# A change to a kernel

A Trainium2 kernel in raw Bass. Each change is traced through the code before it is run; then its result is given, and at the end why.

## The inputs

From the reference program:

~~~python
kernel_name = 'mk_recurrent_d1_jaxref_r8_b679c6'
~~~

The reference program's inputs, by name, type and shape:

~~~text
L0_attn_x: float32 [2, 2048, 128]
L0_attn_Wq: float32 [128, 1024]
L0_attn_Wk: float32 [128, 1024]
L0_attn_Wv: float32 [128, 1024]
L0_attn_Wb: float32 [128, 8]
L0_attn_Wa: float32 [128, 8]
L0_attn_Wo: float32 [1024, 128]
L0_attn_ln1_w: float32 [128]
L0_attn_ln1_b: float32 [128]
L0_attn_ln2_w: float32 [128]
L0_attn_ln2_b: float32 [128]
L0_attn_W1: float32 [128, 512]
L0_attn_b1: float32 [512]
L0_attn_W2: float32 [512, 128]
L0_attn_b2: float32 [128]
L0_ffn_gate_weight: float32 [32, 128]
L0_ffn_e_score_correction_bias: float32 [32]
L0_ffn_experts_gate_up: float32 [32, 128, 128]
L0_ffn_experts_down: float32 [32, 128, 64]
L0_ffn_shared_gate_w: float32 [128, 128]
L0_ffn_shared_up_w: float32 [128, 128]
L0_ffn_shared_down_w: float32 [128, 128]
~~~

## The kernel

This version passes the check below. Parts that the changes do not touch are left out, as marked.

~~~python
from contextlib import ExitStack
import numpy as np
import concourse.bass as bass
from concourse import mybir
ALU = mybir.AluOpType
ACT = mybir.ActivationFunctionType
F32 = mybir.dt.float32
BF16 = mybir.dt.bfloat16
I32 = mybir.dt.int32
AX_X = mybir.AxisListType.X
P = 128
HALF = 4
W4 = HALF * P
# ... lines 14 to 20 left out
CHUNK = 8
# ... lines 22 to 27 left out
def nth(i, part=1, of=1):
    return of * i + part
def build(nc, x, wqkv, wba, wo, ln1, ln2, w1, b1, w2, b2, gate_t, ecb, wd, sh_gu, sh_down,
          c_ident, c_incl, c_after, c_level, c_eye, c_restart, c_slot, out):
    B, T, D = x.shape
    H = wo.shape[1]
# ... lines 34 to 38 left out
    HALVES = H // HALF
    STEPS = T // P
    TILES = B * STEPS
    GROUPS = TILES * HALVES
    CHUNKS = TILES // CHUNK
    RH = max(1, TILES // RT)
    NT = min(RT, TILES)
# ... lines 46 to 60 left out
    NQ = NK * H
    NL = len(LEVELS)
    NZ = 2 * H
    with ExitStack() as ctx:
        def sb(name, shape, dt=F32):
            return ctx.enter_context(nc.sbuf_tensor(name, shape, dt))
        def ps(name):
            return ctx.enter_context(nc.psum_tensor(name, [P, W4], F32))
        def dram(name, shape, dt=F32):
            return nc.dram_tensor(name, shape, dt, kind="Internal").ap()
        wqkv_sb = sb("wqkv_sb", [P, 3, H * P])
        wba_sb = sb("wba_sb", [P, 2 * H])
        wo_sb = sb("wo_sb", [P, H, P])
# ... lines 74 to 84 left out
        incl = sb("incl", [P, P])
        after = sb("after", [P, P])
# ... lines 87 to 91 left out
        below = sb("below", [P, P], BF16)
        onesb = sb("onesb", [P, P], BF16)
        earlier = sb("earlier", [P, P], BF16)
        slot_ids = sb("slot_ids", [P, 2])
        xn = sb("xn", [P, TILES, P])
        stat = sb("stat", [P, TILES, 6])
        mv = sb("mv", [P, TILES, 2])
        r0 = sb("r0", [P, CHUNK])
        r1 = sb("r1", [P, TILES])
        r2 = sb("r2", [P, TILES])
        beta = sb("beta", [P, TILES, H])
        la = sb("la", [P, TILES, H])
# ... lines 104 to 109 stand in the diff
        place = [0]
        def here(n):
            at = place[0]
            place[0] += n
            assert place[0] <= REGION, place[0]
            return region[:, at:at + n]
        n0 = here(2 * CHUNK * P).rearrange("p (a j d) -> p a j d", a=2, j=CHUNK)
        xnT = here(CHUNK * P).rearrange("p (j d) -> p j d", j=CHUNK)
        nTc = here(CHUNK * P).rearrange("p (j d) -> p j d", j=CHUNK)
        place[0] = KEEP
        zm = here(CHUNK * NZ).rearrange("p (t z) -> p t z", t=CHUNK)
        ez = here(CHUNK * NZ).rearrange("p (t z) -> p t z", t=CHUNK)
        nz = here(CHUNK * H).rearrange("p (t z) -> p t z", t=CHUNK)
# ... lines 123 to 157 left out
        owner_dram = dram("owner_scratch", (P, 2), I32)
        xs_dram = dram("xs_scratch", (SLOTS * P, P))
        ys_dram = dram("ys_scratch", (SLOTS * P, P))
        sh_dram = dram("sh_scratch", (TILES, P, P))
        s_dram = dram("s_scratch", (TILES, P, P))
# ... lines 163 to 169 left out
        ey = here(2 * MB * P).rearrange("p (a j d) -> p a j d", a=2, j=MB)
        place[0] = 0
        gath = here(4 * (TOPK + 1) * P).rearrange("p (a k d) -> p a k d", a=4, k=TOPK + 1)
        xres = here(4 * P).rearrange("p (a d) -> p a d", a=4)
        sres = here(4 * P).rearrange("p (a d) -> p a d", a=4)
        mix = here(2 * P).rearrange("p (a d) -> p a d", a=2)
        gsil = here(2 * P).rearrange("p (a d) -> p a d", a=2)
        fy = here(P)
        fo = here(2 * P).rearrange("p (a d) -> p a d", a=2)
        shx = sb("shx", [P, 2, P])
        shh = sb("shh", [P, 2, P])
        shy = sb("shy", [P, 2, P])
# ... lines 182 to 188 stand in the diff
        kT = sb("kT", [P, 4, W4])
        qT = sb("qT", [P, W4])
        qgT = sb("qgT", [P, 4, W4])
        rhsD = sb("rhsD", [P, W4])
        expD = sb("expD", [P, W4])
        decay = sb("decay", [P, W4])
        MA = sb("MA", [P, 4, HALF, 2, P])
        blkM = sb("blkM", [NQ, BASE, BASE])
        blkT = sb("blkT", [NQ, 2, BASE, BASE])
        blkP = sb("blkP", [NQ, BASE, BASE])
        base = sb("base", [P, 2, HALVES, HALF, P])
        blocks_dram = dram("blocks_scratch", (NK, H, BASE, BASE))
        inverted_dram = dram("inverted_scratch", (NK, 2 * H, BASE * BASE))
        Wt = sb("Wt", [P, 2, W4])
        Tm = sb("Tm", [P, W4])
        Qm = sb("Qm", [P, W4])
        S = sb("S", [P, B, H, P])
        R = sb("R", [P, W4])
        U = sb("U", [P, W4])
        OT = sb("OT", [P, 2, W4])
# ... lines 209 to 220 left out
        psA = [ps("psA0"), ps("psA1")]
# ... lines 222 to 227 left out
        def sem(name):
            return ctx.enter_context(nc.semaphore(name))
# ... lines 230 to 234 left out
        x_in = [sem(f"x_in{k}") for k in range(CHUNKS)]
# ... lines 236 to 254 left out
        decays_ready = sem("decays_ready")
# ... lines 256 to 268 left out
        shares_ready = sem("shares_ready")
        zeros_ready = sem("zeros_ready")
        zeroed = sem("zeroed")
        scattered = sem("scattered")
        q_done = sem("q_done")
        k_done = sem("k_done")
        v_done = sem("v_done")
        q_ready = sem("q_ready")
        k_ready = sem("k_ready")
        v_ready = sem("v_ready")
        squares_ready = sem("squares_ready")
        sums_ready = sem("sums_ready")
# ... lines 281 to 290 stand in the diff
        rhsD_ready = sem("rhsD_ready")
        D_done = sem("D_done")
        expD_ready = sem("expD_ready")
        decay_ready = sem("decay_ready")
        products_done = sem("products_done")
        MA_ready = sem("MA_ready")
        diagonal_set = sem("diagonal_set")
        P_done = sem("P_done")
        Q_ready = sem("Q_ready")
        T_done = sem("T_done")
        W_done = sem("W_done")
        T_ready = sem("T_ready")
# ... lines 303 to 312 left out
        OT_done = sem("OT_done")
# ... lines 314 to 358 left out
        def heads(t, n=HALF):
            return t.rearrange("p (h d) -> p h d", h=n)
        def along(t, n):
            return t.unsqueeze(len(t.shape)).to_broadcast([*t.shape, n])
        def across(t, n):
            return t.unsqueeze(1).to_broadcast([t.shape[0], n, t.shape[1]])
        def tile(s):
            return s // 2
        def dec_of(j, s):
            h0_ = (s % 2) * HALF
            return dec[:, j, tile(s), h0_:h0_ + HALF]
        early = [(wba_sb, wba), (ln1_sb, ln1), (gate_sb, gate_t), (ident, c_ident), (incl, c_incl), (after, c_after)]
# ... lines 371 to 375 left out
        def alive(s, total=GROUPS):
            return 0 <= s < total
# ... lines 378 to 381 left out
            p = s - SH0
            return p if 0 <= p < TILES // 2 else None
        def finals_at(s):
            return [t for t in range(TILES) if fslot(t) == s]
        @block.sync
        def _(sp):
            def rows(t):
                step = (t // B) * P
                return slice(step, step + P)
            def load_nT(t):
                sp.wait_ge(nT_out, nth(t // CHUNK, 16, 16))
# ... lines 393 to 398 stand in the diff
                for k in range(NK):
                    c = slice(k * BASE, (k + 1) * BASE)
                    sp.dma_start(blocks_dram[k].rearrange("h j i -> j h i"),
                                 MA[c, r:r + 2, :, 0, c].rearrange("j g h i -> j (g h) i")).then_inc(blocks_out, 16)
                sp.wait_ge(blocks_out, nth(t, 16 * NK, 16 * NK))
                sp.dma_start(blkM[:].rearrange("q j i -> q (j i)"),
                             blocks_dram.rearrange("k h j i -> (k h) (j i)")).then_inc(blocks_in, 16)
            def inverses_in_place(t):
                sp.wait_ge(block_steps, nth(t, 2 * BASE, 2 * BASE))
                for a in range(2):
                    sp.dma_start(inverted_dram[:, a * H:(a + 1) * H, :],
# ... lines 410 to 413 left out
                for k in range(NK):
                    c = slice(k * BASE, (k + 1) * BASE)
# ... lines 416 to 470 left out
                sp.dma_start(nT_dram[c * CHUNK:(c + 1) * CHUNK].rearrange("j p d -> p j d"), nTc).then_inc(nT_out, 16)
            load_x(0)
            for dst, src in early:
                sp.dma_start(dst[:], src).then_inc(early_weights, 16)
            sp.dma_start(wqkv_sb[:], wqkv).then_inc(first_weights, 16)
            for c in range(1, CHUNKS):
                load_x(c)
            for dst, src in loads:
                sp.dma_start(dst[:], src).then_inc(weights, 16)
            sp.dma_start(b2_sb[:], b2.partition_broadcast(P)).then_inc(weights, 16)
            sp.dma_start(ecb_sb[:], ecb.partition_broadcast(P)).then_inc(weights, 16)
# ... lines 482 to 487 stand in the diff
                blocks = even and alive(t, TILES)
                ft = tile(s - LAGF)
                qa, qb = batches_at(s)
                pa, pb = batches_at(s - 1)
                na, nb = batches_at(s + 1)
                for f in finals_at(s - 2):
                    store(f)
                if blocks:
                    blocks_to_partitions(t)
                if pb is not None:
                    store_batch(pb)
# ... lines 499 to 505 left out
                if s + 1 < CHUNKS:
                    spill_nT(s + 1)
                if s == min(3, CHUNKS):
                    sp.wait_ge(n0_turned, CHUNKS)
                    sp.wait_ge(logits_done, CHUNKS)
                    sp.wait_ge(nT_out, 16 * CHUNKS)
                    sp.dma_start(restart, c_restart).then_inc(restart_in, 16)
                if s == SCAT0:
                    owners()
                if shared_at(s - 1) is not None:
                    store_shared(shared_at(s - 1))
                if nb is not None:
# ... lines 518 to 523 stand in the diff
                    load_again(f)
                if blocks:
                    inverses_in_place(t)
            for f in finals_at(NSLOTS - 2):
                store(f)
            for k in range(2):
                sp.wait_ge(y_out[k], 16 * TILES // 2)
        @block.tensor
        def _(pe):
            def chunk_T(c):
                pe.wait_ge(n0_ready, nth(c))
                if c:
                    pe.wait_ge(xnT_ready, nth(c - 1, 2, 2))
                    pe.wait_ge(nTc_ready, nth(c - 1, 2, 2))
                for j in range(CHUNK):
                    last = nc.tensor.transpose(psB[j // HALF][:, (j % HALF) * P:(j % HALF + 1) * P], xn[:, c * CHUNK + j, :], ident[:])
                last.then_inc(xn_turned, 1)
                for j in range(CHUNK):
                    last = nc.tensor.transpose(psC[j // HALF][:, (j % HALF) * P:(j % HALF + 1) * P], n0[:, c % 2, j, :], ident[:])
                last.then_inc(n0_turned, 1)
# ... lines 544 to 550 stand in the diff
                last.then_inc(logits_done, 1)
                pe.wait_ge(nTc_ready, nth(c, 2, 2))
                for j in range(CHUNK):
                    last = nc.tensor.matmul(bank[:, Z0 + j * NZ:Z0 + (j + 1) * NZ], nTc[:, j, :], wba_sb[:], start=True, stop=True)
                last.then_inc(z_done, 1)
            def cum(c):
                pe.wait_ge(logalpha_ready, nth(c))
                bank = psLM[c % 2]
                n = CHUNK * H
                rhs = la[:, c * CHUNK:(c + 1) * CHUNK, :].rearrange("p t h -> p (t h)")
# ... lines 561 to 567 stand in the diff
                nc.tensor.matmul(psM[:, 0:E], onesb[:], chosen[:, 17 + TILES - 1, :], start=False, stop=True).then_inc(counts_done, 1)
            def ranks(hh):
                if hh:
                    pe.wait_ge(ranks_taken, hh)
                else:
                    pe.wait_ge(counts_taken, 1)
                nc.tensor.matmul(psM[:, 0:NT * E], onesb[:], seenA[:, 16 + hh * NT:16 + (hh + 1) * NT, :].rearrange("p t e -> p (t e)"),
                                 start=True, stop=False)
                nc.tensor.matmul(psM[:, 0:NT * E], earlier[:], chosen[:, 17 + hh * NT:17 + (hh + 1) * NT, :].rearrange("p t e -> p (t e)"),
                                 start=False, stop=True).then_inc(ranks_done, 1)
            def begin():
                pe.wait_ge(early_weights, n_early)
# ... lines 580 to 584 left out
            def project(s, what, bank):
                half = s % 2
                return nc.tensor.matmul(psA[bank][:], nT[:, tile(s) % 4, :],
                                        wqkv_sb[:, what, half * W4:(half + 1) * W4], start=True, stop=True)
# ... lines 589 to 595 left out
                project(s, 1, 1).then_inc(k_done, 1)
            def project_v(s):
                pe.wait_ge(q_ready, nth(s))
                project(s, 2, 0).then_inc(v_done, 1)
            def turn_hat(which, bank):
                for h in range(HALF):
                    last = nc.tensor.transpose(psA[bank][:, h * P:(h + 1) * P], hat[:, which, h * P:(h + 1) * P], ident[:])
                return last
            def turn_kq(s):
                pe.wait_ge(hats_ready, nth(s, 1, 2))
                pe.wait_ge(k_ready, nth(s))
                turn_hat(0, 1).then_inc(k_turned, 1)
# ... lines 608 to 617 stand in the diff
                nc.tensor.matmul(psA[0][:], after[:], rhsD[:], start=True, stop=False)
                for h in range(HALF):
                    last = nc.tensor.matmul(psA[0][:, h * P:(h + 1) * P], identb[:], below[:], start=False,
                                            stop=h == HALF - 1)
                last.then_inc(D_done, 1)
            def products(s, part):
# ... lines 624 to 631 stand in the diff
                    nc.tensor.matmul(psA[part][:, j * 2 * P:j * 2 * P + P], kT[:, r, c], kT[:, r, c], start=True, stop=True)
                    last = nc.tensor.matmul(psA[part][:, j * 2 * P + P:(j + 1) * 2 * P], kT[:, r, c], qT[:, c], start=True, stop=True)
                last.then_inc(products_done, 1)
            def inv_P(s, l):
                if l:
                    pe.wait_ge(T_ready, nth(s, l, NL - 1))
                    pe.wait_ge(W_ready, nth(s, l, NL))
                else:
                    pe.wait_ge(base_ready, nth(tile(s), 16 * NK, 16 * NK))
                    if alive(s - 1):
                        pe.wait_ge(W_ready, nth(s - 1, NL, NL))
                for h in range(HALF):
                    c = slice(h * P, (h + 1) * P)
# ... lines 645 to 647 left out
            def inv_TW(s, l):
# ... lines 649 to 653 left out
                for h in range(HALF):
                    c = slice(h * P, (h + 1) * P)
                    last = nc.tensor.matmul(psB[1][:, c], W[h], Qm[:, c], start=True, stop=True)
                last.then_inc(T_done, 1)
                for h in range(HALF):
                    c = slice(h * P, (h + 1) * P)
# ... lines 660 to 687 left out
            def rec_U(s):
# ... lines 689 to 692 left out
                for h in range(HALF):
                    c = slice(h * P, (h + 1) * P)
                    last = nc.tensor.matmul(psC[1][:, c], Wt[:, s % 2, c], R[:, c], start=True, stop=True)
                last.then_inc(U_done, 1)
            def rec_out(s):
                pe.wait_ge(U_ready, nth(s))
                pe.wait_ge(qgT_ready, nth(s))
                r = s % 4
                for h in range(HALF):
                    hh = (s % 2) * HALF + h
                    c = slice(h * P, (h + 1) * P)
                    nc.tensor.matmul(psC[0][:, c], S[:, tile(s) % B, hh, :], qgT[:, r, c], start=True, stop=False)
                    last = nc.tensor.matmul(psC[0][:, c], U[:, c], MA[:, r, h, 1, :], start=False, stop=True)
                last.then_inc(OT_done, 1)
            def rec_dS(s):
                r = s % 4
                for h in range(HALF):
                    c = slice(h * P, (h + 1) * P)
# ... lines 711 to 761 left out
            def fin_x1(t):
# ... lines 763 to 765 left out
                for h in range(H):
                    gg = h // HALF
                    c = (h % HALF) * P
                    last = nc.tensor.matmul(psL[:, 256:384], OT[:, gg, c:c + P], wo_sb[:, h, :],
                                            start=(h == 0), stop=(h == H - 1))
# ... lines 771 to 787 left out
            for s in range(NSLOTS):
# ... lines 789 to 797 left out
                if s == min(2, CHUNKS):
# ... lines 799 to 803 left out
                if 1 <= s < CHUNKS:
                    chunk_z(s)
                if 2 <= s < CHUNKS + 1:
# ... lines 807 to 823 left out
                if s + 1 < CHUNKS:
# ... lines 825 to 842 left out
                    shared_hT(sp_)
                if qb is not None:
                    moe_T(qb)
                if b:
                    inv_TW(bs, 1)
                if c:
                    rec_out(cs)
                if qb is not None:
                    moe_G(qb)
                if c:
                    rec_dS(cs)
                if f:
# ... lines 855 to 862 stand in the diff
                    ranks(0)
                if a:
                    decays(s)
                if sp_ is not None:
                    shared_Y(sp_)
                if b:
                    last_W(bs)
                if qb is not None:
                    moe_Y(qb)
                if a:
                    products(s, 0)
                    products(s, 1)
# ... lines 875 to 878 left out
        def _(act):
# ... lines 880 to 890 left out
            def chunk_nT(c):
# ... lines 892 to 895 left out
                for k in range(2):
                    nc.scalar.activation(nTc[:, k * HALF:(k + 1) * HALF, :], heads(psC[k][:]), ACT.Identity,
                                         bias=ln1_sb[:, 1:2], scale=ln1_sb[:, 0:1]).then_inc(nTc_ready, 1)
            def begin():
# ... lines 900 to 905 left out
                if CHUNKS > 1:
# ... lines 907 to 909 left out
                for i in range(part * ZEROS // of, (part + 1) * ZEROS // of):
                    act.dma_start(xs_dram[i * ZR:(i + 1) * ZR, :].rearrange("(p n) d -> p (n d)", p=P), zeros).then_inc(zeroed, 16)
            def gate_exps(c):
                act.wait_ge(z_ready, nth(c, 3, 3))
                if c:
                    act.wait_ge(sigmoid_ready, nth(c - 1, 2, 2))
                nc.scalar.activation(ez, zm, ACT.Exp, scale=-1.0).then_inc(expz_ready, 1)
                act.wait_ge(clamped, nth(c))
                sc = scores[:, c * CHUNK:(c + 1) * CHUNK, :]
                nc.scalar.activation(sc, sc, ACT.Exp, scale=-1.0).then_inc(exps_ready, 1)
                act.wait_ge(sigmoid_ready, nth(c, 1, 2))
# ... lines 921 to 938 stand in the diff
                    act.wait_ge(kdec_ready, nth(s - 2))
                nc.scalar.activation(qk[:, p, 1, :], psA[1][:], ACT.Silu).then_inc(k_ready, 1)
            def squares(s):
                act.wait_ge(k_ready, nth(s))
                if alive(s - 1):
                    act.wait_ge(k_turned, nth(s - 1))
                    act.wait_ge(q_turned, nth(s - 1))
                nc.scalar.activation(qk2.rearrange("p a d -> p (a d)"), qk[:, s % 2].rearrange("p a d -> p (a d)"), ACT.Square).then_inc(squares_ready, 1)
            def silu_v(s):
                act.wait_ge(v_done, nth(s))
                if alive(s - 4):
                    act.wait_ge(R_ready, nth(s - 4))
                nc.scalar.activation(v[:, s % 4, :], psA[0][:], ACT.Silu).then_inc(v_ready, 1)
            def copy_kT(s):
                act.wait_ge(k_turned, nth(s))
# ... lines 954 to 964 stand in the diff
                act.wait_ge(D_done, nth(s))
                if alive(s - 1):
                    act.wait_ge(decay_ready, nth(s - 1))
                nc.scalar.activation(expD[:], psA[0][:], ACT.Exp, scale=-1.0).then_inc(expD_ready, 1)
            def inv_W(s, l):
                act.wait_ge(W_done, nth(s, l + 1, NL))
                nc.scalar.copy(Wt[:, s % 2, :], psB[0][:]).then_inc(W_ready, 1)
            def last_W(s):
                act.wait_ge(W_done, nth(s, NL, NL))
                nc.scalar.copy(heads(Wt[0:HP, s % 2, :])[:, :, HP:P],
                               psB[0][0:HP, HALF * HP:W4].rearrange("p (h d) -> p h d", h=HALF)).then_inc(W_ready, 1)
# ... lines 976 to 980 left out
            def rec_OT(s):
                act.wait_ge(OT_done, nth(s))
                if alive(s - 2):
                    act.wait_ge(x1_done, nth(tile(s - 2)))
                nc.scalar.copy(OT[:, s % 2, :], psC[0][:]).then_inc(OT_ready, 1)
            def moe_xT(q):
                act.wait_ge(xs_turned, nth(q))
                nc.scalar.copy(xsT.rearrange("p j d -> p (j d)"), psM[:]).then_inc(xsT_ready, 1)
            def moe_silu(q):
                act.wait_ge(gu_done, nth(q))
                nc.scalar.activation(sgl, heads(psM[:])[:, :, 0:I], ACT.Silu).then_inc(sgl_ready, 1)
            def moe_y(q):
# ... lines 993 to 995 left out
                nc.scalar.copy(ey[:, q % 2].rearrange("p j d -> p (j d)"), psM[:]).then_inc(ey_ready, 1)
            def shared_xT(p):
                act.wait_ge(shx_turned, nth(p))
                nc.scalar.copy(shx[:].rearrange("p j d -> p (j d)"), psM[:, 0:2 * P]).then_inc(shx_ready, 1)
# ... lines 1000 to 1002 left out
            def shared_y(p):
# ... lines 1004 to 1006 left out
                nc.scalar.copy(shy[:].rearrange("p j d -> p (j d)"), psM[:, 0:2 * P]).then_inc(shy_ready, 1)
# ... lines 1008 to 1020 left out
            for s in range(NSLOTS):
# ... lines 1022 to 1042 left out
                if s + 1 < CHUNKS:
# ... lines 1044 to 1048 left out
                if c:
                    rec_U(cs)
                if qa is not None:
                    moe_y(qa)
                if a:
                    copy_kT(s)
                if qb is not None:
                    moe_xT(qb)
                if b:
                    inv_W(bs, 1)
                if c:
                    rec_OT(cs)
# ... lines 1061 to 1067 stand in the diff
                if 2 <= s < CHUNKS + 1:
                    decay_exps(s - 1)
                if s + 2 < CHUNKS:
                    chunk_n0(s + 2)
                if s < 2:
                    zero_rows(s, 2)
                if sp_ is not None:
                    shared_y(sp_)
                if b:
                    last_W(bs)
                if f:
                    fin_gelu(ft)
# ... lines 1080 to 1082 left out
        def _(dve):
            def begin():
# ... lines 1085 to 1089 left out
                nc.vector.tensor_tensor(earlier[:], incl[:], ident[:], ALU.subtract)
                nc.vector.tensor_scalar(below[:], incl[:], -BIG, BIG, ALU.mult, ALU.add).then_inc(constants_ready, 2)
                chunk_stats(0)
                if CHUNKS > 1:
# ... lines 1094 to 1096 left out
                if CHUNKS > 1:
# ... lines 1098 to 1114 left out
            def chunk_xn(c):
                dve.wait_ge(rstd_ready, nth(c, 2, 6))
                for j in range(CHUNK):
                    t = c * CHUNK + j
                    nc.vector.tensor_scalar(xn[:, t, :], xn[:, t, :], mv[:, t, 0:1], r1[:, t:t + 1],
                                            ALU.subtract, ALU.mult).then_inc(xn_ready, 1)
            def chunk_xnT(c):
# ... lines 1122 to 1124 left out
                for k in range(2):
                    nc.vector.tensor_copy(xnT[:, k * HALF:(k + 1) * HALF, :], heads(psB[k][:])).then_inc(xnT_ready, 1)
            def chunk_clamp(c):
                bank = psLM[c % 2]
                zp = bank[:, Z0:Z0 + CHUNK * NZ].rearrange("p (t z) -> p t z", t=CHUNK)
# ... lines 1130 to 1133 left out
                nc.vector.tensor_scalar(nz, zp[:, :, H:NZ], -1.0, 0.0, ALU.mult, ALU.max).then_inc(z_ready, 1)
                nc.vector.tensor_scalar(zm[:, :, 0:H], zp[:, :, 0:H], -80.0, None, ALU.max).then_inc(z_ready, 1)
                dve.wait_ge(z_ready, nth(c, 2, 3))
                nc.vector.scalar_tensor_tensor(zm[:, :, H:NZ], nz, 2.0, zp[:, :, H:NZ], ALU.mult, ALU.add).then_inc(z_ready, 1)
                nc.vector.tensor_scalar(scores[:, c * CHUNK:(c + 1) * CHUNK, :].rearrange("p t e -> p (t e)"), bank[:, 0:Z0],
                                        -80.0, None, ALU.max).then_inc(clamped, 1)
            def gates(c):
# ... lines 1141 to 1143 left out
                nc.vector.reciprocal(beta[:, c * CHUNK:(c + 1) * CHUNK, :], ez[:, :, 0:H]).then_inc(sigmoid_ready, 1)
            def gates_end(c):
                dve.wait_ge(logz_ready, nth(c))
                ts = slice(c * CHUNK, (c + 1) * CHUNK)
                nc.vector.tensor_tensor(la[:, ts, :], la[:, ts, :], nz, ALU.add).then_inc(logalpha_ready, 1)
            def router():
# ... lines 1150 to 1154 left out
                def choose(val, thr, k, n, m, mask, dst):
# ... lines 1156 to 1162 left out
                    step(nc.vector.tensor_tensor_scan(run[:, 0:NT * n], mask, eq[:, 0:NT * n], 0.0, ALU.mult, ALU.add))
                    step(nc.vector.tensor_tensor(u, u, cnt.unsqueeze(2).to_broadcast([P, NT, n]), ALU.add))
                    step(nc.vector.scalar_tensor_tensor(u, u, k + 0.5, q, ALU.is_lt, ALU.mult))
                    step(nc.vector.tensor_tensor(dst, u, g, ALU.add))
                def groups_scored(hh):
# ... lines 1168 to 1170 left out
                    dve.wait_ge(exps_ready, (hh + 1) * CHUNKS // RH)
                    step(nc.vector.tensor_scalar(sc, sc, 1.0, None, ALU.add))
                    step(nc.vector.reciprocal(sc, sc))
                def groups_chosen(hh):
# ... lines 1175 to 1182 left out
                    step(nc.vector.tensor_tensor(grouped, grouped, gt_groups[:].unsqueeze(3).to_broadcast([P, NT, NG, EG]), ALU.mult))
                def experts_chosen(hh):
                    ts = slice(hh * NT, (hh + 1) * NT)
                    sc = scores[:, ts, :]
# ... lines 1187 to 1191 left out
                    step(nc.vector.tensor_tensor(sc, sc, mine, ALU.mult))
# ... lines 1193 to 1195 left out
                    step(nc.vector.scalar_tensor_tensor(sc, sc, SCALE, along(winv, E), ALU.mult, ALU.mult))
# ... lines 1197 to 1207 left out
                def laid_out():
# ... lines 1209 to 1213 left out
                    step(nc.vector.tensor_tensor_scan(upto, ones[:, 0:E], tiles_f, 0.0, ALU.mult, ALU.add))
                    step(nc.vector.tensor_tensor(first, upto, tiles_f, ALU.subtract))
                    step(nc.vector.tensor_scalar(first, first, float(P), 1.0, ALU.mult, ALU.add))
                    step(nc.vector.tensor_tensor(owner, across(upto, 2), along(slot_ids[:], E), ALU.is_le))
                    step(nc.vector.tensor_reduce(ownsum, owner, AX_X, ALU.add))
                    nc.vector.tensor_scalar(owner_i[:], ownsum, float(E - 1), None, ALU.min).then_inc(owner_ready, 1)
                def placed(hh):
                    ts = slice(hh * NT, (hh + 1) * NT)
                    dve.wait_ge(ranks_done, nth(hh))
                    pm = posm[:, ts, :]
                    step(nc.vector.tensor_tensor(pm, psM[:, 0:NT * E].rearrange("p (t e) -> p t e", t=NT), across(first, NT), ALU.add))
                    dve.sem_inc(ranks_taken, 1)
                    step(nc.vector.tensor_tensor(pm, pm, chosen[:, 17 + hh * NT:17 + (hh + 1) * NT, :], ALU.mult))
# ... lines 1227 to 1233 left out
            def shares(k):
                nc.vector.tensor_tensor(pick, posm, along(posk[:, :, k], E), ALU.is_equal).then_inc(shares_ready, 1)
                dve.wait_ge(shares_ready, nth(k, 1, 3))
                nc.vector.tensor_tensor(weighed, pick, scores, ALU.mult).then_inc(shares_ready, 1)
# ... lines 1238 to 1240 left out
            def block_rows(t, which):
# ... lines 1242 to 1247 left out
                        dve.wait_ge(inverted_out, nth(t - 1, 32, 32))
                    step(nc.vector.tensor_copy(blkT[:, 0], eye[:]), 1)
                for j in which:
                    rest, left = BASE - 1 - j, j + 1
                    step(nc.vector.tensor_tensor(
                        blkP[:, 0:rest, 0:left],
                        blkM[:, j, left:BASE].unsqueeze(2).to_broadcast([NQ, rest, left]),
                        blkT[:, 0, j, 0:left].unsqueeze(1).to_broadcast([NQ, rest, left]), ALU.mult), 2 * j + 2)
                    step(nc.vector.tensor_tensor(blkT[:, 0, left:BASE, 0:left], blkT[:, 0, left:BASE, 0:left],
                                                 blkP[:, 0:rest, 0:left], ALU.subtract), 2 * j + 3)
                if which[-1] == BASE - 2:
                    nc.vector.tensor_copy(blkT[:, 1], blkT[:, 0].rearrange("q i j -> q j i")).then_inc(block_steps, 1)
# ... lines 1260 to 1271 stand in the diff
                nc.vector.tensor_tensor(heads(hat[:, 1, :]), heads(qk[:, p, 0, :]), along(rn[:, 0, 0:HALF], P),
                                        ALU.mult).then_inc(hats_ready, 1)
            def copy_Tq(s):
# ... lines 1275 to 1280 stand in the diff
                dve.wait_ge(decay_ready, nth(s))
                if alive(s - 4):
                    dve.wait_ge(OT_done, nth(s - 4))
                for part in range(2):
                    dve.wait_ge(products_done, nth(s, part + 1, 2))
                    d = decay[:, part * 2 * P:(part + 1) * 2 * P].rearrange("p (h i) -> p h i", h=2)
                    nc.vector.tensor_tensor(
                        MA[:, r, 2 * part:2 * part + 2, :, :],
                        psA[part][:].rearrange("p (h a i) -> p h a i", h=2, a=2),
                        d.unsqueeze(2).to_broadcast([P, 2, 2, P]), ALU.mult).then_inc(MA_ready, 1)
            def inv_Q(s, l):
                dve.wait_ge(P_done, nth(s, l + 1, NL))
# ... lines 1293 to 1295 left out
                nc.vector.tensor_tensor(heads(Qm[:]), heads(psB[0][:]), across(level[:, l, :], HALF), ALU.mult).then_inc(Q_ready, 1)
# ... lines 1297 to 1299 left out
            def last_Q(s):
                dve.wait_ge(P_done, nth(s, NL, NL))
                nc.vector.tensor_scalar(Qm[HP:P, 0:W4 // 2], psB[0][HP:P, 0:W4 // 2], -1.0, None,
                                        ALU.mult).then_inc(Q_ready, 1)
            def rec_R(s):
                dve.wait_ge(KS_done, nth(s))
                if tile(s) % CHUNK == 0:
                    dve.wait_ge(decays_ready, nth(tile(s) // CHUNK, 2, 2))
                d = dec_of(0, s)
                for h in range(HALF):
                    c = slice(h * P, (h + 1) * P)
                    last = nc.vector.scalar_tensor_tensor(R[:, c], psC[0][:, c], d[:, h:h + 1],
                                                          v[:, s % 4, c], ALU.mult, ALU.subtract)
                last.then_inc(R_ready, 1)
            def rec_S(s):
# ... lines 1315 to 1317 left out
                d = dec_of(2, s)
                for h in range(HALF):
                    c = slice(h * P, (h + 1) * P)
                    st = S[:, tile(s) % B, (s % 2) * HALF + h, :]
                    last = nc.vector.scalar_tensor_tensor(st, st, d[:, h:h + 1], psC[1][:, c], ALU.mult, ALU.add)
                last.then_inc(S_ready, 1)
            def moe_h(q):
                dve.wait_ge(sgl_ready, nth(q))
                nc.vector.tensor_tensor(eh, heads(psM[:])[:, :, I:2 * I], sgl, ALU.mult).then_inc(eh_ready, 1)
# ... lines 1327 to 1329 left out
            def shared_h(p):
                dve.wait_ge(shs_ready, nth(p))
                nc.vector.tensor_tensor(shh[:], psM[:].rearrange("p (j d) -> p j d", j=2)[:, :, P:2 * P], shh[:], ALU.mult).then_inc(shh_ready, 1)
# ... lines 1333 to 1345 left out
            def fin_h0(t):
                dve.wait_ge(x1rstd_ready, nth(t, 2, 2))
                nc.vector.tensor_scalar(h0[:], x1[:], fmv[:, 0:1], frstd[:, 1:2], ALU.subtract, ALU.mult).then_inc(h0_ready, 1)
            def fin_hT(t):
                dve.wait_ge(h0_turned, nth(t))
                nc.vector.tensor_scalar(hT2[:], psL[:, 384:512], ln2_sb[:, 0:1], ln2_sb[:, 1:2], ALU.mult, ALU.add).then_inc(hT_ready, 1)
# ... lines 1352 to 1357 left out
            def fin_out(t):
# ... lines 1359 to 1361 left out
                nc.vector.tensor_tensor(fy, sres[:, t % 4, :], gsil[:, t % 2, :], ALU.mult).then_inc(y_ready, 1)
# ... lines 1363 to 1366 left out
            def mixing(t):
# ... lines 1368 to 1372 left out
                for k in range(TOPK):
                    nc.vector.scalar_tensor_tensor(m, gath[:, t % 4, k, :], share[:, k, t:t + 1],
                                                   m if k else gath[:, t % 4, TOPK, :], ALU.mult, ALU.add).then_inc(mixed, 1)
# ... lines 1376 to 1379 left out
            for s in range(NSLOTS):
# ... lines 1381 to 1392 left out
                if 2 <= s < CHUNKS + 1:
# ... lines 1394 to 1400 left out
                if 1 <= s < CHUNKS:
# ... lines 1402 to 1420 left out
                if s + 1 < CHUNKS:
                    chunk_xnT(s + 1)
                if s + 2 < CHUNKS:
# ... lines 1424 to 1456 left out
                if s + 2 < CHUNKS:
# ... lines 1458 to 1460 left out
                if 1 <= s < CHUNKS:
# ... lines 1462 to 1479 left out
        def _(pool):
            def begin():
                pool.wait_ge(constants_ready, 2)
                chunk_rsqrt(0)
                if CHUNKS > 1:
                    chunk_rsqrt(1)
            def chunk_rsqrt(c):
                ts = slice(c * CHUNK, (c + 1) * CHUNK)
                var = mv[:, ts, 1]
# ... lines 1489 to 1493 left out
                nc.gpsimd.tensor_tensor(r1[:, ts], r0[:], nhalf[:], ALU.pow).then_inc(rstd_ready, 1)
                pool.wait_ge(rstd_ready, nth(c, 2, 6))
                nc.gpsimd.tensor_tensor(r0[:], var, r1[:, ts], ALU.mult).then_inc(rstd_ready, 1)
                pool.wait_ge(rstd_ready, nth(c, 3, 6))
                nc.gpsimd.tensor_tensor(r0[:], r0[:], r1[:, ts], ALU.mult).then_inc(rstd_ready, 1)
# ... lines 1499 to 1501 left out
                nc.gpsimd.tensor_tensor(r2[:, ts], r0[:], nhalf[:], ALU.pow).then_inc(rstd_ready, 1)
# ... lines 1503 to 1517 left out
            def fin_rsqrt(t):
                pool.wait_ge(x1stats_ready, nth(t, 2, 2))
                pool.sem_inc(passed, 1)
                nc.gpsimd.tensor_scalar(frstd[:, 0:1], fmv[:, 1:2], EPS, None, ALU.add).then_inc(x1rstd_ready, 1)
                pool.wait_ge(x1rstd_ready, nth(t, 1, 2))
                nc.gpsimd.tensor_tensor(frstd[:, 1:2], frstd[:, 0:1], nhalf[:, 0:1], ALU.pow).then_inc(x1rstd_ready, 1)
            def norms(s):
                half = s % 2
                hs = slice(half * HALF, (half + 1) * HALF)
                pool.wait_ge(sums_ready, nth(s))
                if tile(s) % CHUNK == 0:
# ... lines 1529 to 1552 stand in the diff
                nc.gpsimd.tensor_tensor(heads(kdec[:, s % 4, :]), heads(qk[:, s % 2, 1, :]),
                                        along(rn[:, 2, HALF:2 * HALF], P), ALU.mult).then_inc(kdec_ready, 1)
            def rhs_D(s):
                half = s % 2
                if alive(s - 1):
                    pool.wait_ge(D_done, nth(s - 1))
                nc.gpsimd.tensor_tensor(heads(rhsD[:]), across(incl[:], HALF),
                                        along(la[:, tile(s), half * HALF:(half + 1) * HALF], P), ALU.mult).then_inc(rhsD_ready, 1)
            def beta_decay(s):
                half = s % 2
                pool.wait_ge(expD_ready, nth(s))
                if alive(s - 1):
                    pool.wait_ge(MA_ready, nth(s - 1, 2, 2))
                nc.gpsimd.tensor_tensor(heads(decay[:]), heads(expD[:]),
                                        along(beta[:, tile(s), half * HALF:(half + 1) * HALF], P), ALU.mult).then_inc(decay_ready, 1)
# ... lines 1568 to 1575 left out
                if t:
                    pool.wait_ge(s_ready, nth(t - 1))
                nc.gpsimd.tensor_tensor(x1b[:], x1[:], b2_sb[:], ALU.add).then_inc(x1b_ready, 1)
            begin()
            for s in range(NSLOTS):
                a = alive(s)
                f = s % 2 == 0 and alive(s - LAGF)
                ft = tile(s - LAGF)
                mine = range(PER * (s - SCAT0), min(SCATS, PER * (s - SCAT0 + 1))) if s >= SCAT0 else range(0)
                most = -(-2 * len(mine) // 3)
                coming = finals_at(s + 1)
                if f:
# ... lines 1588 to 1594 stand in the diff
                for t in coming[0:1]:
                    gather(t)
                for i in mine[0:most]:
                    scatter(i)
# ... lines 1599 to 1604 stand in the diff
                for t in coming[1:2]:
                    gather(t)
                for i in mine[most:]:
                    scatter(i)
def kernel(**inputs):
    import concourse.bacc as bacc
    from concourse.bass_utils import run_bass_kernel_spmd
    a = {k.replace("L0_attn_", "a_").replace("L0_ffn_", "f_"): np.asarray(v) for k, v in inputs.items()}
    D = a["a_x"].shape[-1]
    H = a["a_Wb"].shape[1]
    F = a["a_W1"].shape[1]
    E, two_i, _ = a["f_experts_gate_up"].shape
# ... lines 1617 to 1629 left out
    arrays = dict(
# ... lines 1631 to 1633 left out
        wo=put(a["a_Wo"].reshape(H, P, D).transpose(1, 0, 2)),
# ... lines 1635 to 1649 left out
        c_eye=put(np.broadcast_to(np.eye(BASE, dtype=np.float32), (P // BASE * H, BASE, BASE))),
# ... lines 1651 to 1660 left out
~~~

## The check

Each version is built for the chip and then run in the instruction-level simulator with its race detector on. The run must end, and the outputs must be finite and agree with the reference within bounds. A version can fail by a data race, a semaphore race, a deadlock, NaN or inf, wrong values, a read of memory that it has not written, or a refusal by the build. The simulator fills memory that was never written with NaN and refuses most reads of bytes that still belong to an earlier tile.

## Change 1, to the kernel above

~~~diff
--- before.py
+++ after.py
@@ -104,6 +104,7 @@
         dec = sb("dec", [P, 3, TILES, H])
         nT = sb("nT", [P, 4, P])
         nT_dram = dram("nT_scratch", (TILES, P, P))
+        E_dram = dram("E_scratch", (TILES, H * P))
         REGION = 7424
         KEEP = 4736
         region = sb("region", [P, REGION])
@@ -182,7 +183,9 @@
         qk = sb("qk", [P, 2, 2, W4])
         ssq = sb("ssq", [P, 2 * HALF])
         rn = sb("rn", [P, 3, 2 * HALF])
-        hat = sb("hat", [P, 3, W4])
+        hat = sb("hat", [P, 2, W4])
+        Eb = sb("Eb", [P, 2, W4])
+        erow = sb("erow", [CHUNK * H, P])
         qk2 = hat[:, 0:2, :]
         v = sb("v", [P, 4, W4])
         kdec = sb("kdec", [P, 4, W4])
@@ -281,10 +284,13 @@
         norms_ready = sem("norms_ready")
         hats_ready = sem("hats_ready")
         kdec_ready = sem("kdec_ready")
-        qg_ready = sem("qg_ready")
+        cumT_done = sem("cumT_done")
+        erow_ready = sem("erow_ready")
+        erow_out = sem("erow_out")
+        E_in = [sem(f"E_in{k}") for k in range(2)]
+        beta_folded = sem("beta_folded")
         k_turned = sem("k_turned")
         q_turned = sem("q_turned")
-        qg_turned = sem("qg_turned")
         kT_ready = sem("kT_ready")
         qT_ready = sem("qT_ready")
         qgT_ready = sem("qgT_ready")
@@ -393,6 +399,14 @@
                 if alive(2 * (t - 4)):
                     sp.wait_ge(v_done, nth(2 * (t - 4) + 1))
                 sp.dma_start(nT[:, t % 4, :], nT_dram[t]).then_inc(nT_in[t % 4], 16)
+            def spill_E(c):
+                sp.wait_ge(erow_ready, nth(c))
+                sp.dma_start(E_dram[c * CHUNK:(c + 1) * CHUNK, :].rearrange("t (h i) -> (t h) i", h=H), erow[:]).then_inc(erow_out, 16)
+            def load_E(s):
+                sp.wait_ge(erow_out, nth(tile(s) // CHUNK, 16, 16))
+                if alive(s - 2):
+                    sp.wait_ge(qgT_ready, nth(s - 2))
+                sp.dma_start(Eb[:, s % 2, :], E_dram[tile(s), (s % 2) * W4:(s % 2 + 1) * W4].partition_broadcast(P)).then_inc(E_in[s % 2], 16)
             def blocks_to_partitions(t):
                 sp.wait_ge(diagonal_set, nth(2 * t + 1))
                 r = (2 * t) % 4
@@ -482,6 +496,9 @@
             spill_nT(0)
             for t in range(min(4, TILES)):
                 load_nT(t)
+            spill_E(0)
+            for k in range(2):
+                load_E(k)
             for s in range(NSLOTS):
                 even = s % 2 == 0
                 t = tile(s - 2)
@@ -518,6 +535,10 @@
                     load_rows(nb)
                 if qa is not None:
                     store_batch(qa)
+                if alive(s + 2) and tile(s + 2) % CHUNK == 0 and s % 2 == 0:
+                    spill_E(tile(s + 2) // CHUNK)
+                if alive(s + 2):
+                    load_E(s + 2)
                 if not even and alive(ft, TILES) and s >= LAGF:
                     store_s(ft)
                 for f in finals_at(s + 1):
@@ -544,7 +565,7 @@
             def chunk_z(c):
                 pe.wait_ge(xnT_ready, nth(c, 2, 2))
                 if c >= 2:
-                    pe.wait_ge(decays_ready, nth(c - 2, 2, 2))
+                    pe.wait_ge(erow_ready, nth(c - 2))
                 bank = psLM[c % 2]
                 for j in range(CHUNK):
                     last = nc.tensor.matmul(bank[:, j * E:(j + 1) * E], xnT[:, j, :], gate_sb[:], start=True, stop=True)
@@ -561,7 +582,9 @@
                 nc.tensor.matmul(bank[:, Z0:Z0 + n], ones[:], rhs, start=True, stop=True)
                 nc.tensor.matmul(bank[:, Z0 + 2 * n:Z0 + 3 * n], incl[:], rhs, start=True, stop=True)
                 nc.tensor.matmul(bank[:, Z0 + 3 * n:Z0 + 4 * n], after[:], rhs, start=True, stop=True).then_inc(cum_done, 1)
+                nc.tensor.matmul(bank[0:n, 0:P], rhs, incl[:], start=True, stop=True).then_inc(cumT_done, 1)
             def counts():
+                pe.wait_ge(erow_ready, CHUNKS)
                 pe.wait_ge(seen_ready, 1)
                 pe.wait_ge(clamped, RH)
                 nc.tensor.matmul(psM[:, 0:E], onesb[:], seenA[:, 16 + TILES - 1, :], start=True, stop=False)
@@ -608,10 +631,6 @@
                 pe.wait_ge(hats_ready, nth(s, 2, 2))
                 pe.wait_ge(v_ready, nth(s))
                 turn_hat(1, 0).then_inc(q_turned, 1)
-            def turn_qg(s):
-                pe.wait_ge(qg_ready, nth(s))
-                pe.wait_ge(kT_ready, nth(s))
-                turn_hat(2, 1).then_inc(qg_turned, 1)
             def decays(s):
                 pe.wait_ge(rhsD_ready, nth(s))
                 pe.wait_ge(qT_ready, nth(s))
@@ -624,8 +643,6 @@
                 if part == 0:
                     pe.wait_ge(kT_ready, nth(s))
                     pe.wait_ge(expD_ready, nth(s))
-                else:
-                    pe.wait_ge(qgT_ready, nth(s))
                 r = s % 4
                 for j in range(2):
                     c = slice((2 * part + j) * P, (2 * part + j + 1) * P)
@@ -855,8 +872,6 @@
                     fin_w1(ft)
                 if b:
                     last_P(bs)
-                if a:
-                    turn_qg(s)
                 if qb is not None:
                     moe_hT(qb)
                 if s == SCAT0 - 1:
@@ -921,18 +936,21 @@
                 nc.scalar.activation(la[:, c * CHUNK:(c + 1) * CHUNK, :], ez[:, :, H:NZ], ACT.Ln).then_inc(logz_ready, 1)
             def decay_exps(c):
                 act.wait_ge(cum_done, nth(c))
+                act.wait_ge(cumT_done, nth(c))
                 bank = psLM[c % 2]
                 n = CHUNK * H
                 ts = slice(c * CHUNK, (c + 1) * CHUNK)
                 nc.scalar.activation(dec[:, 0:2, ts, :], bank[:, Z0 + 2 * n:Z0 + 4 * n].rearrange("p (j t h) -> p j t h", j=2, t=CHUNK),
                                      ACT.Exp, scale=-1.0).then_inc(decays_ready, 1)
                 nc.scalar.activation(dec[:, 2, ts, :], bank[:, Z0:Z0 + n].rearrange("p (t h) -> p t h", t=CHUNK), ACT.Exp, scale=-1.0).then_inc(decays_ready, 1)
+                if c:
+                    act.wait_ge(erow_out, nth(c - 1, 16, 16))
+                nc.scalar.activation(erow[:], bank[0:n, 0:P], ACT.Exp, scale=-1.0).then_inc(erow_ready, 1)
             def silu_qk(s):
                 p = s % 2
                 act.wait_ge(q_done, nth(s))
                 if alive(s - 2):
                     act.wait_ge(hats_ready, nth(s - 2, 2, 2))
-                    act.wait_ge(qg_ready, nth(s - 2))
                 nc.scalar.activation(qk[:, p, 0, :], psA[0][:], ACT.Silu).then_inc(q_ready, 1)
                 act.wait_ge(k_done, nth(s))
                 if alive(s - 2):
@@ -954,11 +972,6 @@
                 if alive(s - 4):
                     act.wait_ge(KS_done, nth(s - 4))
                 nc.scalar.copy(kT[:, s % 4, :], psA[1][:]).then_inc(kT_ready, 1)
-            def copy_qgT(s):
-                act.wait_ge(qg_turned, nth(s))
-                if alive(s - 4):
-                    act.wait_ge(OT_done, nth(s - 4))
-                nc.scalar.copy(qgT[:, s % 4, :], psA[1][:]).then_inc(qgT_ready, 1)
             def exp_D(s):
                 if s % 2 == 0:
                     use_exp_and_ln()
@@ -1061,7 +1074,6 @@
                 if qb is not None:
                     moe_silu(qb)
                 if a:
-                    copy_qgT(s)
                     exp_D(s)
                 if 1 <= s < CHUNKS:
                     gate_exps(s)
@@ -1260,12 +1272,10 @@
             def sums(s):
                 dve.wait_ge(squares_ready, nth(s))
                 if alive(s - 1):
-                    dve.wait_ge(norms_ready, nth(s - 1, 5, 5))
+                    dve.wait_ge(norms_ready, nth(s - 1, 3, 3))
                 nc.vector.tensor_reduce(ssq[:], qk2.rearrange("p a (h d) -> p (a h) d", h=HALF), AX_X, ALU.add).then_inc(sums_ready, 1)
             def hats(s):
-                dve.wait_ge(norms_ready, nth(s, 2, 5))
-                if alive(s - 1):
-                    dve.wait_ge(qg_turned, nth(s - 1))
+                dve.wait_ge(norms_ready, nth(s, 2, 3))
                 p = s % 2
                 nc.vector.tensor_tensor(heads(hat[:, 0, :]), heads(qk[:, p, 1, :]), along(rn[:, 0, HALF:2 * HALF], P),
                                         ALU.mult).then_inc(hats_ready, 1)
@@ -1275,6 +1285,7 @@
                 dve.wait_ge(q_turned, nth(s))
                 if alive(s - 1):
                     dve.wait_ge(products_done, nth(s - 1, 2, 2))
+                    dve.wait_ge(qgT_ready, nth(s - 1))
                 nc.vector.tensor_copy(qT[:], psA[0][:]).then_inc(qT_ready, 1)
             def products(s):
                 r = s % 4
@@ -1529,24 +1540,25 @@
                     pool.wait_ge(logalpha_ready, nth(tile(s) // CHUNK))
                     pool.wait_ge(sigmoid_ready, nth(tile(s) // CHUNK, 2, 2))
                     pool.wait_ge(decays_ready, nth(tile(s) // CHUNK, 2, 2))
+                    if s % 2 == 0:
+                        ts = slice(tile(s), tile(s) + CHUNK)
+                        nc.gpsimd.tensor_tensor(dec[:, 1, ts, :], dec[:, 1, ts, :], beta[:, ts, :], ALU.mult).then_inc(beta_folded, 1)
+                        pool.wait_ge(beta_folded, nth(tile(s) // CHUNK))
                 if alive(s - 1):
                     pool.wait_ge(hats_ready, nth(s - 1, 2, 2))
                 pool.sem_inc(passed, 1)
                 nc.gpsimd.tensor_scalar(rn[:, 1, :], ssq[:], L2EPS, None, ALU.add).then_inc(norms_ready, 1)
-                pool.wait_ge(norms_ready, nth(s, 1, 5))
+                pool.wait_ge(norms_ready, nth(s, 1, 3))
                 nc.gpsimd.tensor_tensor(rn[:, 0, :], rn[:, 1, :], nhalf[:], ALU.pow).then_inc(norms_ready, 1)
-                pool.wait_ge(norms_ready, nth(s, 2, 5))
-                nc.gpsimd.tensor_tensor(rn[:, 2, 0:HALF], rn[:, 0, 0:HALF], dec_of(0, s), ALU.mult).then_inc(norms_ready, 1)
-                nc.gpsimd.tensor_tensor(rn[:, 1, 0:HALF], rn[:, 0, HALF:2 * HALF], dec_of(1, s), ALU.mult).then_inc(norms_ready, 1)
-                pool.wait_ge(norms_ready, nth(s, 4, 5))
-                nc.gpsimd.tensor_tensor(rn[:, 2, HALF:2 * HALF], rn[:, 1, 0:HALF],
-                                        beta[:, tile(s), hs], ALU.mult).then_inc(norms_ready, 1)
-                pool.wait_ge(norms_ready, nth(s, 5, 5))
-            def scale_q(s):
-                if alive(s - 1):
-                    pool.wait_ge(qg_turned, nth(s - 1))
-                nc.gpsimd.tensor_tensor(heads(hat[:, 2, :]), heads(qk[:, s % 2, 0, :]),
-                                        along(rn[:, 2, 0:HALF], P), ALU.mult).then_inc(qg_ready, 1)
+                pool.wait_ge(norms_ready, nth(s, 2, 3))
+                nc.gpsimd.tensor_tensor(rn[:, 2, HALF:2 * HALF], rn[:, 0, HALF:2 * HALF], dec_of(1, s), ALU.mult).then_inc(norms_ready, 1)
+                pool.wait_ge(norms_ready, nth(s, 3, 3))
+            def scale_qT(s):
+                pool.wait_ge(qT_ready, nth(s))
+                pool.wait_ge(E_in[s % 2], nth(s // 2, 16, 16))
+                if alive(s - 4):
+                    pool.wait_ge(OT_done, nth(s - 4))
+                nc.gpsimd.tensor_tensor(qgT[:, s % 4, :], qT[:], Eb[:, s % 2, :], ALU.mult).then_inc(qgT_ready, 1)
             def scale_k(s):
                 if alive(s - 4):
                     pool.wait_ge(dS_done, nth(s - 4))
@@ -1588,7 +1600,6 @@
                     fin_rsqrt(ft)
                 if a:
                     norms(s)
-                    scale_q(s)
                     rhs_D(s)
                 if f:
                     fin_bias(ft)
@@ -1599,6 +1610,7 @@
                 if s + 2 < CHUNKS:
                     chunk_rsqrt(s + 2)
                 if a:
+                    scale_qT(s)
                     scale_k(s)
                     beta_decay(s)
                     diagonal(s)
~~~

### Trace

1. The diff, hunk by hunk.
- DRAM: `E_dram` (TILES, H*P) is added.
- SBUF: `hat` shrinks from 3 to 2 planes. `Eb` [P,2,W4] and `erow` [CHUNK*H,P] are new.
- Semaphores: `qg_ready` and `qg_turned` go. `cumT_done`, `erow_ready`, `erow_out`, `E_in[0..1]` and `beta_folded` come.
- SP: `spill_E(c)` and `load_E(s)` are defined. `spill_E(0)`, `load_E(0)` and `load_E(1)` run before the slots. Inside the slots come a conditional `spill_E` and `load_E(s + 2)`.
- PE: `chunk_z` waits on `erow_ready`. `cum` gets a fourth matmul into `bank[0:n, 0:P]`. `counts` waits for `erow_ready` at CHUNKS. `turn_qg` goes. `products` part 1 loses its `qgT_ready` wait.
- ACT: `decay_exps` adds a `cumT_done` wait, an `erow_out` wait and the write of `erow`. `silu_qk` loses its `qg_ready` wait. `copy_qgT` goes.
- DVE: the `norms_ready` period goes from 5 to 3. `hats` loses `qg_turned`. `copy_Tq` gains `qgT_ready(s-1)`.
- Pool: `dec[:,1]` is multiplied by beta once per chunk. `norms` has 3 increments. `scale_q` becomes `scale_qT`, which writes `qgT`.

2. The transposed cumulative sum. `half = s % 2` with heads in groups of four gives H = 8, so n = 64. The matmul has K = 128, 64 output partitions and 128 columns. It computes the sum over p of `la[p,(t h)] * incl[p,i]`, the transpose of the existing `incl` product. ACT applies Exp with scale -1, the same factor as `dec[:,0]`. Does the write at columns 0:128 destroy logits that are still needed? `cum` waits `logalpha_ready`. That follows `logz_ready`, which ACT raises after `act.wait_ge(clamped, nth(c))` in `gate_exps`. DVE has therefore read the logits. `start=True` clears bits and not data, as the Trainium skill's PSUM page states, so the three earlier products survive.

3. Could ACT read the bank while PE still writes it? `cum_done` rises one matmul early, but `act.wait_ge(cumT_done, nth(c))` stands before every read. That closes it. Reuse of the bank is held by `erow_ready`, which comes after all three ACT reads on a FIFO engine.

4. E layout. `erow` row (t h) goes to `E_dram[t, h*P + i]`. `load_E(s)` takes `(s % 2) * W4` up to W4 more, the four heads of that half, broadcast over partitions. `qT[:, h*P + i]` is multiplied by exp(-cum_i) for that head. The values match the old `rn[:,2,0:HALF]` scaling.

5. `E_in` counts. For s = 0, 2, 4 the targets on `E_in[0]` are 16, 32, 48. `load_E(s)` waits `qgT_ready` for s-2, and Pool raised that only after its own wait for the earlier load. Only one DMA is in flight per semaphore, and the old `Eb` slot has been read. This is sound.

6. Removed waits. Part 1 of `products` overwrites `psA[1]`. Its last reader is now `copy_kT`, and part 0 waits `kT_ready`. `psA[0]` is held by `qT_ready` in `decays`, and by `expD_ready` later. `qT` is overwritten only after `qgT_ready(s-1)` and the products of s-1. `qgT` slot s%4 is written after `OT_done(s-4)`. For `silu_qk`, the q plane's last readers are the squares and the hats, and `hats_ready` for s-2 remains. No race is found here.

7. Pool. `norms` increments three times, and the targets nth(s,1,3), nth(s,2,3) and nth(s,3,3) agree with it. At s = 0 `ts` covers tiles 0 to 7 and at s = 16 tiles 8 to 15. The fold waits for `decays_ready` and `sigmoid_ready`, and the product then waits for `beta_folded`. Each core works on its own partitions. All operands of `scale_qT` and the fold are in SBUF, as Pool needs.

8. The start. SP blocks in `spill_E(0)` for `erow_ready` >= 1. The call site of `decay_exps(0)` is left out. However, `norms(0)` already waits for `decays_ready` of chunk 0, and the x loads, weights and first nT loads are issued before this point. No later SP work is shown to be needed, so no fault is claimed here.

9. Later chunks: when is `erow` freed? ACT executes
`if 2 <= s < CHUNKS + 1: decay_exps(s - 1)`, and inside it `act.wait_ge(erow_out, nth(c - 1, 16, 16))`.
At slot 2, c = 1 waits for `erow_out` >= 16, which `spill_E(0)` supplies. At slot 3, c = 2 waits for `erow_out` >= 32, which only `spill_E(1)` supplies. SP issues that where `alive(s + 2) and tile(s + 2) % CHUNK == 0 and s % 2 == 0`. Tile 8 is reached at s + 2 = 16, so at slot 14.

10. Does c = 2 exist? It needs CHUNKS >= 3. Printed lines narrow it. `if s == min(3, CHUNKS)` differs from plain CHUNKS only for CHUNKS >= 4. At slot 3 SP there waits `nT_out` for 16*CHUNKS after having issued `spill_nT` up to chunk 4 at most (the s + 1 call, made only if `s + 1 < CHUNKS`), and it waits `logits_done` for CHUNKS, while PE's `chunk_z` reaches chunk 3 in that slot. CHUNKS = 4 fits exactly. The padding of 16 in `seenA[:, 16 + ...]` fits a doubling scan over 32 tiles, and the `hh` halves in `ranks` fit two rounds. TILES = 32 and CHUNKS = 4 are therefore strongly indicated.

11. Could SP reach slot 14 while ACT stands in slot 3? In slot 4 SP executes `load_E(6)`, which waits `qgT_ready` >= 5. That is `scale_qT(4)`, which needs `qT_ready(4)`, `q_turned(4)`, `hats_ready` and `norms`. Those need `sums` and `squares(4)`, and `silu_qk(4)` on ACT. ACT is in order and still inside slot 3, waiting for `erow_out` 32. SP thus never passes slot 4, and `spill_E(1)` at slot 14 is never issued. The cycle is ACT slot 3 → SP slot 14 → SP slot 4 → ACT slot 4. No timing breaks it.

12. Other places. SBUF grows by 4096 + 512 - 2048 = 2560 bytes per partition, and the total cannot be formed. Semaphores grow by four net, again with no total. `counts` waits for `erow_ready` at CHUNKS, which is also unreachable once ACT is stuck.

13. Ranking. The data path, the PSUM bank order and the semaphore counts hold in the printed lines. The single `erow` buffer is freed by a spill placed twelve slots late. With more than two chunks ACT's wait in slot 3 can never be met, on every schedule. Forecast: deadlock. The remaining doubt is the tile count, since two chunks would pass this point.

Verdict before the run: it deadlocks (chance of passing: 11 in 100).

### Result

The version deadlocked.

~~~text
DeadlockException: Deadlock detected!
simulate(): machine quiescent with 42 timeline(s) still parked — deadlock:
  core 0 I-14278: parked on SemWait { wait: SyncWait { sync_type: semaphore, id: 162, ant_name: Some("erow_out"), wait_mode: sem_ge_imm, wait_value: Some(32), wait_reg: None }, receive_overhead_ns: 8 }
  core 0 I-159: parked on SemWait { wait: SyncWait { sync_type: semaphore, id: 170, ant_name: Some("qgT_ready"), wait_mode: sem_ge_imm, wait_value: Some(5), wait_reg: None }, receive_overhead_ns: 0 }
  core 0 I-17442: parked on SemWait { wait: SyncWait { sync_type: semaphore, id: 155, ant_name: Some("squares_ready"), wait_mode: sem_ge_imm, wait_value: Some(5), wait_reg: None }, receive_overhead_ns: 11 }
  core 0 I-23529: parked on SemWait { wait: SyncWait { sync_type: semaphore, id: 156, ant_name: Some("sums_ready"), wait_mode: sem_ge_imm, wait_value: Some(5), wait_reg: None }, receive_overhead_ns: 8 }
  core 0 I-5482: parked on SemWait { wait: SyncWait { sync_type: semaphore, id: 183, ant_name: Some("W_ready"), wait_mode: sem_ge_imm, wait_value: Some(3), wait_reg: None }, receive_overhead_ns: 29 }
[cut]
~~~

## Trying a fix

Steps 9 to 11 found this fault: `erow_out` waiting for 32 is ACT in `decay_exps(2)`, and `qgT_ready` waiting for 5 is SP in `load_E(6)`. The message is cut. Repair: spill chunk s - 1 in slot s, after its `decay_exps`.

~~~diff
--- before.py
+++ after.py
@@ -536,6 +536,6 @@
                 if qa is not None:
                     store_batch(qa)
-                if alive(s + 2) and tile(s + 2) % CHUNK == 0 and s % 2 == 0:
-                    spill_E(tile(s + 2) // CHUNK)
+                if 2 <= s < CHUNKS + 1:
+                    spill_E(s - 1)
                 if alive(s + 2):
                     load_E(s + 2)
~~~

Each chunk's spill is now issued one slot before ACT needs `erow` again, and every spill precedes the first load of its rows. `erow_out` still rises by 16 in order, because each spill follows ACT's wait for the one before. SP now waits for ACT in slots 2 to 4, before `inverses_in_place`. ACT likely needs those inverses only in slot 3. Left-out lines and faults hidden behind the deadlock are the remaining risk. Chance of passing: 80 in 100.

The patched version passed the check.

The run confirms the patch: the deadlock is gone and values and race checks hold, in the simulator only, not on a chip. It cures the fault, giving up some of SP's freedom to run ahead of ACT. "Each chunk's spill" is too wide: `spill_E(0)` stands before the slots, and the last chunk has no later refill. ACT's need of the inverses in slot 3 rests on left-out lines.

## Why change 1 failed

The deciding rule comes from the code: each engine's stream takes its waits in program order, so a drain never runs when it stands behind a wait for work that the engine it should release does only after its blocked refill. Here `spill_E(1)` stands behind SP's wait in `load_E(6)`, which needs ACT's work of slot 4. Before the change `decay_exps` waited only for PE's `cum_done` and filled `dec`, which has room for every tile, so its fill did not wait for SP to drain the buffer it fills. The Trainium skill's page on debugging hangs lists an unsatisfiable set of semaphore waits as a cause of a hang, so a chip would hang too (not run).

The trace in hindsight. The forecast was right, and steps 9 and 11 decided it. Step 10 inferred CHUNKS = 4 from printed lines; the parked 32 settles that a chunk c = 2 exists, though not that there are four. Step 8 rested on a left-out call site of `decay_exps(0)`. Its doubt about the start is settled, because the failing run got as far as the refill for c = 2. The SBUF and semaphore totals left open in step 12 are settled by a build that reached the simulator. The patched version passed, so the data path, bank order and counts of steps 2 to 7 hold under the check.

To carry over. When a change adds a single buffer that one engine refills per chunk and another queue drains, list the slot of each refill and each drain, and check that the drain is not placed behind waits which need work the refilling engine does only after its blocked refill.
